# A change to a kernel

A Trainium2 kernel in Tile for eight cores. Each change is traced through the code before it is run; then its result is given, and at the end why.

## The inputs

From the reference program:

~~~python
kernel_name = 'mk_adj_preln_d2_adj_r2_1636cf'
~~~

The reference program's inputs, by name, type and shape, before any split over the cores:

~~~text
x: bfloat16 [4096, 128]
adj: bfloat16 [4096, 4096]
L0_gnn_embed: bfloat16 [128, 128]
L0_gnn_layer: bfloat16 [256, 128]
L0_gnn_embed_bias: bfloat16 [128]
L0_gnn_layer_bias: bfloat16 [128]
L1_gnn_weight: bfloat16 [128, 128]
L1_gnn_bias: bfloat16 [128]
~~~

## The kernel

This version passes the check below.

~~~python
import contextlib
import ml_dtypes
import numpy as np
import concourse.bass as bass
from concourse import mybir
F32 = mybir.dt.float32
BF16 = mybir.dt.bfloat16
U16 = mybir.dt.uint16
I32 = mybir.dt.int32
U32 = mybir.dt.uint32
AF = mybir.ActivationFunctionType
OP = mybir.AluOpType
AX = mybir.AxisListType
GROUPS = [list(range(8))]
LN_EPS = 1e-5
EPS = 1e-7
MAX_TANH = float(np.float32(1.0 - 1e-6))
MAX_TANH2 = float(np.float32(np.float64(np.float32(1.0 - 1e-6)) ** 2))
STEP = 640.0
BIG = 262144.0
SIGN = 32768.0
TINY = 1e-30
NEG_MIN = float(np.finfo(np.float32).min)
def input_shard_spec():
    c8 = ("core_a", "core_b", "hbm")
    return {"x": (c8, None), "adj": (c8, None)}
def bq(ap, n=128):
    return ap.unsqueeze(2).to_broadcast([128, 4, n])
def bf2(ap):
    return ap.unsqueeze(1).to_broadcast([128, 2, 4])
def bf(ap):
    return ap.unsqueeze(1).to_broadcast([128, 4, ap.shape[-1]])
def kernel(tc, ins, outs):
    nc = tc.nc
    V, S, G, T = nc.vector, nc.scalar, nc.gpsimd, nc.tensor
    x, adj = ins["x"], ins["adj"]
    out = outs[0]
    bf16 = ml_dtypes.bfloat16
    ident_np = np.eye(128, dtype=np.float32)
    tri_np = np.triu(np.full((128, 128), STEP, np.float32), 1) + BIG * ident_np
    const_d = nc.inline_tensor(np.concatenate([ident_np, tri_np], axis=1).astype(bf16), name="const_mats")
    p = np.arange(128)
    digit_np = np.where(p[:, None] // 16 == np.arange(8)[None, :], (p % 16 + 1)[:, None], 0)
    before_np = (p[:, None] < p[None, :]).astype(np.float32)
    limit_np = np.tile(np.repeat([32, 128, 256, 384], 4), (128, 1))
    slot_np = (4 + p[:, None] // 32 == np.arange(8)[None, :]).astype(np.float32)
    const2_np = np.concatenate([digit_np, before_np, np.ones((128, 128)), limit_np, slot_np], axis=1)
    count_d = nc.inline_tensor(np.tile(np.arange(1, 385), (128, 1)).astype(np.uint16), name="const_count")
    const2_d = nc.inline_tensor(const2_np.astype(np.float32).astype(bf16), name="const_rank")
    tab = nc.dram_tensor("pool_table", [4097, 128], BF16)
    with contextlib.ExitStack() as st:
        pool = st.enter_context(tc.sbuf_pool(name="sb", bufs=1))
        rot = st.enter_context(tc.sbuf_pool(name="rot", bufs=3))
        mkp = st.enter_context(tc.sbuf_pool(name="mkp", bufs=8))
        ps = st.enter_context(tc.psum_pool(name="ps", bufs=1))
        def sb(name, shape, dt=F32):
            return pool.tile(shape, dt, name=name)
        xs = sb("xs", [128, 4, 128], BF16)
        nc.sync.dma_start(out=xs[:], in_=x[:, :].rearrange("(p q) f -> p q f", q=4))
        cm = sb("cm", [128, 256], BF16)
        nc.scalar.dma_start(out=cm[:], in_=const_d[:, :])
        ident, tri = cm[:, 0:128], cm[:, 128:256]
        we = sb("we", [128, 128], BF16)
        nc.scalar.dma_start(out=we[:], in_=ins["L0_gnn_embed"][:, :])
        b1 = sb("b1", [128, 128], BF16)
        G.dma_start(out=b1[:], in_=ins["L0_gnn_embed_bias"][:].partition_broadcast(128))
        an = [pool.tile([128, 4, 512], BF16, tag=f"an{c}", name=f"an{c}") for c in range(8)]
        adjr = adj[:, :].rearrange("(p q) j -> p q j", q=4)
        for c in range(8):
            nc.sync.dma_start(out=an[c][:], in_=adjr[:, :, c * 512 : (c + 1) * 512])
        wl = sb("wl", [128, 2, 128], BF16)
        G.dma_start(out=wl[:], in_=ins["L0_gnn_layer"][:, :].rearrange("(c k) f -> k c f", c=2))
        b2 = sb("b2", [128, 128], BF16)
        G.dma_start(out=b2[:], in_=ins["L0_gnn_layer_bias"][:].partition_broadcast(128))
        b3 = sb("b3", [128, 1], BF16)
        wg = sb("wg", [128, 128], BF16)
        cm2 = sb("cm2", [128, 288], BF16)
        digit, before, ones2 = cm2[:, 0:8], cm2[:, 8:136], cm2[:, 136:264]
        limit, slot = cm2[:, 264:280], cm2[:, 280:288]
        count = sb("count", [128, 384], U16)
        ones = sb("ones", [128, 1], BF16)
        V.memset(ones[:], 1.0)
        hot = sb("hot", [128, 1])
        V.memset(hot[:], 0.5)
        ex = sb("ex", [128, 4])
        V.memset(ex[:], -0.5)
        nbig = sb("nbig", [128, 1])
        V.memset(nbig[:], -(BIG - SIGN))
        zrow = sb("zrow", [1, 128], BF16)
        V.memset(zrow[:], 0.0)
        accw = sb("accw", [128, 1024], BF16)
        accd = sb("accd", [128, 512], BF16)
        V.memset(accw[:], 0.0)
        V.memset(accd[:], 0.0)
        at = sb("at", [128, 32, 512], BF16)
        w16 = sb("w16", [128, 32, 512], U16)
        uid = [0]
        def sc(shape=(128, 4)):
            uid[0] += 1
            return pool.tile(list(shape), F32, name=f"sc{uid[0]}")
        def tt(in0, in1, op, shape=(128, 4)):
            o = sc(shape)
            V.tensor_tensor(out=o[:], in0=in0, in1=in1, op=op)
            return o
        def ts(in0, s1, op0, s2=None, op1=None):
            o = sc()
            if op1 is None:
                V.tensor_scalar(out=o[:], in0=in0, scalar1=s1, scalar2=None, op0=op0)
            else:
                V.tensor_scalar(out=o[:], in0=in0, scalar1=s1, scalar2=s2, op0=op0, op1=op1)
            return o
        def stt(in0, s, in1, op0, op1):
            o = sc()
            V.scalar_tensor_tensor(out=o[:], in0=in0, scalar=s, in1=in1, op0=op0, op1=op1)
            return o
        def rowstats(src, mv, q):
            st6 = sc((128, 6))
            V.bn_stats(out=st6[:], in_=src)
            V.bn_aggr(out=mv[:, q], in_=st6[:])
        def rowstats4(srcs, mv):
            st6 = sc((128, 4, 6))
            for q in range(4):
                V.bn_stats(out=st6[:, q], in_=srcs[q])
            for q in range(4):
                V.bn_aggr(out=mv[:, q], in_=st6[:, q])
        def gather(tags, name, srcs):
            dsts = [pool.tile([128, 8, 256], BF16, tag=tags[k], name=f"{name}_{k}") for k in range(2)]
            with tc.collective(replica_groups=GROUPS, shared_outs=[d[:] for d in dsts], sems=2) as cc:
                incs = [
                    cc.remote_dma_broadcast_einops(dsts[k][:], srcs[k][:].rearrange("p q f -> p (q f)"), remote_sem=cc.sems[k], repeat="R p f -> S p R f")
                    for k in range(2)
                ]
                for k in range(2):
                    cc.wait_inc(cc.sems[k], incs[k], acquire=[dsts[k][:]])
            return dsts
        half_tiles = [4 * r + q for half in range(2) for r in range(8) for q in (2 * half, 2 * half + 1)]
        def block(gs, t):
            r, q = divmod(t, 4)
            return gs[q // 2][:, r, (q % 2) * 128 : (q % 2 + 1) * 128]
        def bias_col(w, b, name):
            junk = pool.tile([128, 128], F32, tag="jk", name=name + "_j")
            col = sb(name + "_c", [128, 1])
            V.scalar_tensor_tensor(out=junk[:], in0=w, scalar=1.0, in1=b[:], op0=OP.mult, op1=OP.mult, accum_out=col[:])
            colb = sb(name + "_cb", [128, 1], BF16)
            V.tensor_copy(out=colb[:], in_=col[:])
            return colb
        def sumsq(b, name):
            junk = pool.tile([128, 128], F32, tag="jk", name=name + "_j")
            col = sb(name, [128, 1])
            V.scalar_tensor_tensor(out=junk[:], in0=b[:], scalar=1.0, in1=b[:], op0=OP.mult, op1=OP.mult, accum_out=col[:])
            colp = sb(name + "p", [128, 1])
            V.tensor_scalar(out=colp[:], in0=col[:], scalar1=1.0, scalar2=None, op0=OP.add)
            return col, colp
        def warm(func):
            junk = sc((128, 1))
            S.activation(junk[:], hot[:], func)
        tr_count = [0]
        def at_tr(n, _=None):
            r, u = divmod(n, 2)
            tag = "tp" if tr_count[0] % 5 in (0, 3) else "xr"
            tr_count[0] += 1
            tpa = ps.tile([128, 1024], BF16, tag=tag, bufs=2 if tag == "tp" else 3, name="tpa")
            for v in range(2):
                for q in range(4):
                    src = an[r][:, q].rearrange("p (k s) -> p s k", s=4)[:, 2 * u + v]
                    T.transpose(tpa[:, v * 512 + q * 128 : v * 512 + (q + 1) * 128], src, ident)
            return tpa
        def at_ev(n, tpa, eng):
            dst = at[:, 2 * n : 2 * n + 2].rearrange("p t i -> p (t i)")
            if eng == "a":
                S.copy(dst, tpa[:])
            else:
                V.tensor_copy(out=dst, in_=tpa[:])
        smc = ps.tile([128, 256], F32, tag="sm", bufs=1, name="smc")
        cnt = smc[:, 16:144].rearrange("p (q t) -> p q t", q=4)
        mks = {}
        def mask(r):
            mk = mkp.tile([128, 4, 512], BF16, name="mk")
            V.tensor_scalar(
                out=mk[:].rearrange("p t i -> p (t i)"),
                in0=at[:, 4 * r : 4 * r + 4].rearrange("p t i -> p (t i)"),
                scalar1=0.0, scalar2=None, op0=OP.not_equal,
            )
            mks[r] = mk
        xrs = {}
        def rank_mm(t):
            mk = mks[t // 4]
            xr = ps.tile([128, 512], F32, tag="xr", bufs=3, name="xr")
            T.matmul(xr[:], lhsT=tri, rhs=mk[:, t % 4], start=True, stop=True)
            for q in range(4):
                T.matmul(cnt[:, q, t : t + 1], lhsT=mk[:, t % 4, q * 128 : (q + 1) * 128], rhs=ones[:], start=True, stop=True)
            xrs[t] = xr
        def rank_ev(t, eng):
            xr = xrs.pop(t)
            if eng == "a":
                S.activation(w16[:, t], xr[:], AF.Relu, bias=nbig[:])
            else:
                V.tensor_scalar(out=w16[:, t], in0=xr[:], scalar1=BIG - SIGN, scalar2=0.0, op0=OP.subtract, op1=OP.max)
        m1 = {}
        def first_mask(r):
            m1[r] = pool.tile([128, 4, 512], BF16, tag=f"an{r}", name=f"m1_{r}")
            V.tensor_scalar(
                out=m1[r][:].rearrange("p t i -> p (t i)"),
                in0=w16[:, 4 * r : 4 * r + 4].rearrange("p t i -> p (t i)"),
                scalar1=SIGN, scalar2=None, op0=OP.is_equal,
            )
        cds_ps = []
        def codes(t):
            if not cds_ps:
                for k in range(2):
                    cds_ps.append(ps.tile([128, 2, 256], F32, tag="tp", bufs=2, name=f"cd{k}"))
            r, qj = divmod(t, 4)
            for q in range(4):
                dst = cds_ps[q // 2][:, q % 2].rearrange("p (r o s) -> p r o s", r=8, s=4)[:, r, :, qj]
                T.matmul(dst, lhsT=w16[:, t, q * 128 : (q + 1) * 128].bitcast(BF16), rhs=digit, start=True, stop=True)
        queue = list(range(32))
        order = []
        def fill_mm(k=1):
            for _ in range(k):
                if queue:
                    t = queue.pop(0)
                    rank_mm(t)
                    order.append(t)
        pending_codes = []
        def fill_ev(eng):
            if order:
                t = order.pop(0)
                rank_ev(t, eng)
                pending_codes.append(t)
        def fill_codes(keep=2):
            while len(pending_codes) > keep:
                codes(pending_codes.pop(0))
        PE, ACT, DVE = mybir.EngineType.PE, mybir.EngineType.Activation, mybir.EngineType.DVE
        with tc.manual_schedule(engines={PE, ACT, DVE, mybir.EngineType.Pool}):
            warm(AF.Ln)
            h = sb("h", [128, 4, 128], BF16)
            sqj = sb("sqj", [128, 4, 128])
            mv, s2u, gg, rs, rs2 = sc((128, 4, 2)), sc(), sc(), sc(), sc()
            rowstats4([xs[:, q] for q in range(4)], mv)
            for q in range(4):
                V.tensor_scalar(out=h[:, q], in0=xs[:, q], scalar1=mv[:, q, 0:1], scalar2=0.0, op0=OP.subtract, op1=OP.max)
                S.activation(sqj[:, q], h[:, q], AF.Square, accum_out=s2u[:, q : q + 1])
            vpe = ts(mv[:, :, 1], LN_EPS, OP.add)
            tp = ps.tile([128, 512], BF16, tag="acc", bufs=1, name="tp")
            for q in range(4):
                T.transpose(tp[:, q * 128 : (q + 1) * 128], h[:, q], ident)
            hT = pool.tile([128, 512], BF16, tag="hT", name="hT")
            V.tensor_copy(out=hT[:], in_=tp[:])
            V.reciprocal(rs2[:], vpe[:])
            junk = ps.tile([128, 512], F32, tag="acc", bufs=1, name="junk")
            def keep_warm(k):
                for _ in range(k):
                    T.matmul(junk[:, 0:256], lhsT=ident, rhs=cm[:, 0:256], start=True, stop=True)
            g = ps.tile([128, 4, 128], F32, tag="w", bufs=1, name="g")
            for q in range(4):
                T.matmul(g[:, q], lhsT=hT[:, q * 128 : (q + 1) * 128], rhs=we[:], start=True, stop=True)
            ta0 = at_tr(0)
            ta1 = at_tr(1)
            s2h = tt(s2u[:], rs2[:], OP.mult)
            lo = ts(s2h[:], EPS * EPS, OP.max)
            cl = ts(s2h[:], EPS * EPS, OP.max, MAX_TANH2, OP.min)
            rn, l1, l2 = sc(), sc(), sc()
            G.tensor_tensor(out=rn[:], in0=lo[:], in1=ex[:], op=OP.pow)
            G.tensor_tensor(out=rs[:], in0=vpe[:], in1=ex[:], op=OP.pow)
            for q in range(4):
                S.activation(sqj[:, q], g[:, q], AF.Square, accum_out=gg[:, q : q + 1])
            at_ev(0, ta0, "v")
            eb = bias_col(we[:], b1, "eb")
            y1, y1p = sumsq(b1, "y1")
            for q in range(4):
                T.matmul(smc[:, q : q + 1], lhsT=hT[:, q * 128 : (q + 1) * 128], rhs=eb[:], start=True, stop=True)
            ta2 = at_tr(2)
            keep_warm(3)
            S.activation(l2[:], cl[:], AF.Ln, bias=1.0, scale=-1.0)
            ggc = ts(gg[:], TINY, OP.max)
            rgg = sc()
            G.tensor_tensor(out=rgg[:], in0=ggc[:], in1=ex[:], op=OP.pow)
            n = stt(rn[:], 1.0 / MAX_TANH, cl[:], OP.max, OP.mult)
            S.activation(l1[:], n[:], AF.Ln, bias=1.0)
            warm(AF.Tanh)
            kr = tt(rn[:], rs[:], OP.mult)
            kg = tt(kr[:], ggc[:], OP.mult)
            gbs = sc()
            V.tensor_copy(out=gbs[:], in_=smc[:, 0:4])
            ta = stt(l2[:], -0.5, l1[:], OP.mult, OP.add)
            tk = tt(ta[:], kg[:], OP.mult)
            at_ev(1, ta1, "v")
            ta3 = at_tr(3)
            keep_warm(3)
            nv = tt(tk[:], rgg[:], OP.mult)
            th = sc()
            S.activation(th[:], nv[:], AF.Tanh)
            warm(AF.Ln)
            at_ev(2, ta2, "a")
            ta4 = at_tr(4)
            keep_warm(8)
            ta5 = at_tr(5)
            keep_warm(8)
            ta6 = at_tr(6)
            keep_warm(8)
            ta7 = at_tr(7)
            keep_warm(8)
            def mob(th, rgg, gb, y2, y2p):
                s = tt(th[:], rgg[:], OP.mult)
                x2 = tt(th[:], th[:], OP.mult)
                a0 = stt(s[:], 2.0, gb[:], OP.mult, OP.mult)
                den = stt(x2[:], y2[:], a0[:], OP.mult, OP.add)
                be = ts(x2[:], -1.0, OP.mult, 1.0, OP.add)
                dc = ts(den[:], 1.0, OP.add, EPS, OP.max)
                a1 = ts(a0[:], y2p[:], OP.add)
                rd = sc()
                V.reciprocal(rd[:], dc[:])
                al = tt(s[:], a1[:], OP.mult)
                return al, be, rd, den, a1, x2
            al, be, rd, den, a1, x2 = mob(th, rgg, gbs, y1, y1p)
            q1 = stt(x2[:], -1.0, a1[:], OP.add, OP.add)
            qd = stt(den[:], 1.0, q1[:], OP.add, OP.mult)
            r2 = tt(rd[:], rd[:], OP.mult)
            w2 = tt(qd[:], r2[:], OP.mult)
            low = ts(w2[:], EPS * EPS, OP.max)
            clw = ts(w2[:], EPS * EPS, OP.max, MAX_TANH2, OP.min)
            rnw, l1w, l2w = sc(), sc(), sc()
            G.tensor_tensor(out=rnw[:], in0=low[:], in1=ex[:], op=OP.pow)
            t1 = pool.tile([128, 4, 128], F32, tag="t1", name="t1")
            t2 = pool.tile([128, 4, 128], F32, tag="t2", name="t2")
            for q in (2, 3):
                S.activation(t2[:, q], b1[:], AF.Copy, scale=be[:, q : q + 1])
            S.activation(l2w[:], clw[:], AF.Ln, bias=1.0, scale=-1.0)
            for q in range(4):
                if q < 2:
                    V.tensor_scalar(out=t2[:, q], in0=b1[:], scalar1=be[:, q : q + 1], scalar2=None, op0=OP.mult)
                V.scalar_tensor_tensor(out=t1[:, q], in0=g[:, q], scalar=al[:, q : q + 1], in1=t2[:, q], op0=OP.mult, op1=OP.add)
            nw = stt(rnw[:], 1.0 / MAX_TANH, clw[:], OP.max, OP.mult)
            S.activation(l1w[:], nw[:], AF.Ln, bias=1.0)
            rl0 = tt(rd[:], rnw[:], OP.mult)
            tw = stt(l2w[:], -0.5, l1w[:], OP.mult, OP.add)
            rl = tt(rl0[:], tw[:], OP.mult)
            v0 = [pool.tile([128, 2, 128], BF16, tag=f"v0_{k}", name=f"v0_{k}") for k in range(2)]
            for q in range(4):
                if q % 2:
                    S.activation(v0[q // 2][:, q % 2], t1[:, q], AF.Copy, scale=rl[:, q : q + 1])
                else:
                    V.tensor_scalar(out=v0[q // 2][:, q % 2], in0=t1[:, q], scalar1=rl[:, q : q + 1], scalar2=None, op0=OP.mult)
            g0 = gather(("ga0", "ga1"), "g0", v0)
            G.dma_start(out=b3[:], in_=ins["L1_gnn_bias"][:].unsqueeze(1))
            G.dma_start(out=cm2[:], in_=const2_d[:, :])
            G.dma_start(out=wg[:], in_=ins["L1_gnn_weight"][:, :])
            G.dma_start(out=count[:], in_=count_d[:, :])
            G.dma_start(out=tab[0:1, :], in_=zrow[:])
            mt = ps.tile([128, 512], F32, tag="acc", bufs=1, name="mt")
            ahead = [3, 4, 5, 6, 7]
            tas = dict(zip(ahead, (ta3, ta4, ta5, ta6, ta7)))
            waiting = [8, 10, 12, 14, 9, 11, 13, 15]
            steps = ahead + waiting
            for k, n in enumerate(steps[:9]):
                at_ev(n, tas.pop(n), "a" if k % 5 in (1, 3) else "v")
                if waiting:
                    m = waiting.pop(0)
                    tas[m] = at_tr(m)
            l1b = bias_col(wl[:, 0], b2, "l1b")
            l2b = bias_col(wl[:, 1], b2, "l2b")
            y2, y2p = sumsq(b2, "y2")
            hq1 = sb("hq1", [128, 4, 128])
            ss1 = sc()
            rest = steps[9:]
            for k, t in enumerate(half_tiles):
                T.matmul(mt[:], lhsT=block(g0, t), rhs=at[:, t], start=(k == 0), stop=(k == 31))
                if k in (1, 4, 7, 10) and rest:
                    n = rest.pop(0)
                    at_ev(n, tas.pop(n), "a" if len(rest) % 2 else "v")
                if k == 12:
                    for r in range(8):
                        mask(r)
                if k == 14:
                    for q in range(4):
                        T.matmul(smc[:, 4 + q : 5 + q], lhsT=hT[:, q * 128 : (q + 1) * 128], rhs=l1b[:], start=True, stop=True)
                    hq1p = ps.tile([128, 4, 128], F32, tag="w", bufs=1, name="hq1p")
                    for q in range(4):
                        T.matmul(hq1p[:, q], lhsT=hT[:, q * 128 : (q + 1) * 128], rhs=wl[:, 0], start=True, stop=True)
                    for q in range(4):
                        S.activation(hq1[:, q], hq1p[:, q], AF.Copy, scale=rs[:, q : q + 1])
                    warm(AF.Tanh)
                if 16 <= k <= 27 and k % 2 == 0:
                    fill_mm()
                    fill_ev("a")
            gl1 = tt(smc[:, 4:8], rs[:], OP.mult)
            mT = pool.tile([128, 512], BF16, tag="mT", name="mT")
            msq = pool.tile([128, 512], BF16, tag="msq", name="msq")
            S.activation(msq[:], mt[:], AF.Square)
            S.copy(mT[:], mt[:])
            for q in range(4):
                T.matmul(smc[:, 8 + q : 9 + q], lhsT=msq[:, q * 128 : (q + 1) * 128], rhs=ones[:], start=True, stop=True)
            mc = ts(smc[:, 8:12], TINY, OP.max)
            rm = sc()
            G.tensor_tensor(out=rm[:], in0=mc[:], in1=ex[:], op=OP.pow)
            mq = ps.tile([128, 4, 128], F32, tag="w", bufs=1, name="mq")
            for q in range(4):
                T.matmul(mq[:, q], lhsT=mT[:, q * 128 : (q + 1) * 128], rhs=wl[:, 1], start=True, stop=True)
            for q in range(4):
                T.matmul(smc[:, 12 + q : 13 + q], lhsT=mT[:, q * 128 : (q + 1) * 128], rhs=l2b[:], start=True, stop=True)
            rootm = tt(mc[:], rm[:], OP.mult)
            thm = sc()
            S.activation(thm[:], rootm[:], AF.Tanh)
            warm(AF.Ln)
            th2 = tt(thm[:], thm[:], OP.mult)
            ram = tt(thm[:], rm[:], OP.mult)
            nc2 = tt(th2[:], s2h[:], OP.add)
            gb2 = tt(smc[:, 12:16], ram[:], OP.mult)
            fill_mm(3)
            loc = ts(nc2[:], EPS * EPS, OP.max)
            clc = ts(nc2[:], EPS * EPS, OP.max, MAX_TANH2, OP.min)
            rnc, l1c, l2c = sc(), sc(), sc()
            G.tensor_tensor(out=rnc[:], in0=loc[:], in1=ex[:], op=OP.pow)
            S.activation(l2c[:], clc[:], AF.Ln, bias=1.0, scale=-1.0)
            t1 = pool.tile([128, 4, 128], F32, tag="t1", name="t1b")
            t2 = pool.tile([128, 4, 128], F32, tag="t2", name="t2b")
            qv = sb("qv", [128, 4, 128])
            gg2 = sc()
            for q in range(4):
                V.scalar_tensor_tensor(out=qv[:, q], in0=mq[:, q], scalar=ram[:, q : q + 1], in1=hq1[:, q], op0=OP.mult, op1=OP.add)
            for q in range(4):
                V.scalar_tensor_tensor(out=t1[:, q], in0=qv[:, q], scalar=1.0, in1=qv[:, q], op0=OP.mult, op1=OP.mult, accum_out=gg2[:, q : q + 1])
                if q == 1:
                    ncl = stt(rnc[:], 1.0 / MAX_TANH, clc[:], OP.max, OP.mult)
            S.activation(l1c[:], ncl[:], AF.Ln, bias=1.0)
            warm(AF.Tanh)
            ggq = ts(gg2[:], TINY, OP.max)
            rgq = sc()
            G.tensor_tensor(out=rgq[:], in0=ggq[:], in1=ex[:], op=OP.pow)
            gb2 = tt(gb2[:], gl1[:], OP.add)
            kc = tt(rnc[:], ggq[:], OP.mult)
            tcn = stt(l2c[:], -0.5, l1c[:], OP.mult, OP.add)
            tkc = tt(tcn[:], kc[:], OP.mult)
            nv2 = tt(tkc[:], rgq[:], OP.mult)
            thq = sc()
            S.activation(thq[:], nv2[:], AF.Tanh)
            fill_ev("a")
            al2, be2, rd2, _, _, _ = mob(thq, rgq, gb2, y2, y2p)
            for q in range(4):
                S.activation(t2[:, q], b2[:], AF.Copy, scale=be2[:, q : q + 1])
            for k in range(8):
                fill_ev("a")
                fill_codes(1)
                fill_mm()
            x1 = sb("x1", [128, 4, 128])
            h1 = [pool.tile([128, 2, 128], BF16, tag=f"v0_{k}", name=f"h1_{k}") for k in range(2)]
            mv1 = sc((128, 4, 2))
            for q in range(4):
                V.scalar_tensor_tensor(out=t1[:, q], in0=qv[:, q], scalar=al2[:, q : q + 1], in1=t2[:, q], op0=OP.mult, op1=OP.add)
            for q in range(4):
                V.scalar_tensor_tensor(out=x1[:, q], in0=t1[:, q], scalar=rd2[:, q : q + 1], in1=xs[:, q], op0=OP.mult, op1=OP.add)
            rowstats4([x1[:, q] for q in range(4)], mv1)
            vpe1 = ts(mv1[:, :, 1], LN_EPS, OP.add)
            rs1 = sc()
            G.tensor_tensor(out=rs1[:], in0=vpe1[:], in1=ex[:], op=OP.pow)
            for q in range(4):
                V.tensor_scalar(out=t1[:, q], in0=x1[:, q], scalar1=mv1[:, q, 0:1], scalar2=0.0, op0=OP.subtract, op1=OP.max)
            for q in range(4):
                V.tensor_scalar(out=h1[q // 2][:, q % 2], in0=t1[:, q], scalar1=rs1[:, q : q + 1], scalar2=None, op0=OP.mult)
            g1 = gather(("gb0", "gb1"), "g1", h1)
            k = 0
            while queue or order:
                fill_ev("v" if k % 2 else "a")
                k += 1
                fill_codes()
                fill_mm()
            fill_codes(0)
            ut = ps.tile([128, 512], F32, tag="acc", bufs=1, name="ut")
            for k, t in enumerate(half_tiles):
                T.matmul(ut[:], lhsT=block(g1, t), rhs=at[:, t], start=(k == 0), stop=(k == 31))
            cds = pool.tile([128, 4, 256], F32, tag="cds", name="cds")
            S.activation(cds[:, 0:2], cds_ps[0][:], AF.Copy, scale=-(2.0**122))
            S.activation(cds[:, 2:4], cds_ps[1][:], AF.Copy, scale=-(2.0**122))
            cmx = sb("cmx", [128, 4, 32])
            V.tensor_copy(out=cmx[:], in_=cnt)
            some = sb("some", [128, 4, 32])
            V.tensor_scalar(out=some[:], in0=cmx[:], scalar1=1.0, scalar2=None, op0=OP.min)
            deg, nonempty = sc(), sc()
            V.tensor_reduce(out=deg[:], in_=cmx[:], axis=AX.X, op=OP.add)
            V.tensor_reduce(out=nonempty[:], in_=some[:], axis=AX.X, op=OP.add)
            mx1 = sc((128, 1))
            V.tensor_reduce(out=mx1[:], in_=cmx[:], axis=AX.XY, op=OP.max)
            mx8 = sb("mx8", [128, 32])
            ix8 = sb("ix8", [128, 32], U32)
            for q in range(4):
                V.max(out=mx8[:, q * 8 : q * 8 + 8], in_=cds[:, q])
            for q in range(4):
                V.max_index(out=ix8[:, q * 8 : q * 8 + 8], in_max=mx8[:, q * 8 : q * 8 + 8], in_values=cds[:, q])
            mi = sb("mi", [128, 32], I32)
            V.tensor_copy(out=mi[:], in_=mx8[:])
            ix3 = sb("ix3", [128, 32], U32)
            V.tensor_scalar(out=ix3[:], in0=ix8[:], scalar1=3, scalar2=None, op0=OP.bitwise_and)
            base = sb("base", [128, 32])
            V.tensor_scalar(out=base[:], in0=ix8[:], scalar1=16.0, scalar2=-3.0, op0=OP.mult, op1=OP.add)
            dg = sb("dg", [128, 5, 32], I32)
            for k in range(5):
                V.tensor_scalar(out=dg[:, k], in0=mi[:], scalar1=5 * k, scalar2=31, op0=OP.logical_shift_right, op1=OP.bitwise_and)
            V.scalar_tensor_tensor(out=base[:], in0=ix3[:], scalar=-15.0, in1=base[:], op0=OP.mult, op1=OP.add)
            cand = sb("cand", [128, 5, 32])
            V.scalar_tensor_tensor(out=cand[:], in0=dg[:], scalar=4.0, in1=base[:].unsqueeze(1).to_broadcast([128, 5, 32]), op0=OP.mult, op1=OP.add)
            V.scalar_tensor_tensor(out=cand[:], in0=dg[:], scalar=0.0, in1=cand[:], op0=OP.is_gt, op1=OP.mult)
            J = sb("J", [128, 4, 8])
            for q in range(4):
                V.max(out=J[:, q], in_=cand[:, :, q * 8 : q * 8 + 8])
            has = sb("has", [128, 4, 8])
            V.tensor_scalar(out=has[:], in0=J[:], scalar1=0.0, scalar2=None, op0=OP.is_gt)
            ind = sb("ind", [128, 4, 4], BF16)
            V.tensor_copy(out=ind[:, 0], in_=has[:, :, 4])
            for k, (lo_, hi_) in enumerate(((2, 4), (1, 2), (0, 1))):
                V.tensor_tensor(out=ind[:, k + 1], in0=has[:, :, lo_], in1=has[:, :, hi_], op=OP.subtract)
            jh = sb("jh", [128, 4, 2, 8], BF16)
            V.tensor_copy(out=jh[:, :, 0], in_=J[:])
            V.tensor_tensor(out=jh[:, :, 1], in0=J[:], in1=jh[:, :, 0], op=OP.subtract)
            b3f = sb("b3f", [128, 1])
            V.tensor_copy(out=b3f[:], in_=b3[:])
            for r in range(4):
                first_mask(r)
            degb = ts(deg[:], 0.0, OP.is_equal, NEG_MIN, OP.mult)
            x1d = sb("x1d", [128, 4, 128])
            V.tensor_tensor(out=x1d[:], in0=x1[:], in1=bq(degb[:]), op=OP.add)
            uT = pool.tile([128, 512], BF16, tag="mT", name="uT")
            pT = pool.tile([128, 512], BF16, tag="msq", name="pT")
            pr = [sb(f"pr{k}", [128, 256], BF16) for k in range(2)]
            prw = pool.tile([128, 512], BF16, tag="hT", name="prw")
            zps, pts = [], []
            for hf in range(2):
                hs = slice(hf * 256, (hf + 1) * 256)
                S.copy(uT[:, hs], ut[:, hs])
                zp = ps.tile([128, 256], F32, tag="w" if hf == 0 else "xr", bufs=1 if hf == 0 else 3, name="zp")
                T.matmul(zp[:], lhsT=wg[:], rhs=uT[:, hs], start=True, stop=True)
                if hf == 0:
                    V.tensor_scalar(out=pT[:, hs], in0=zp[:], scalar1=b3f[:], scalar2=0.0, op0=OP.add, op1=OP.max)
                else:
                    S.activation(pT[:, hs], zp[:], AF.Relu, bias=b3f[:])
            for hf in range(2):
                pt = ps.tile([128, 256], BF16, tag="xr", bufs=3, name="pt")
                for q in range(2):
                    T.transpose(pt[:, q * 128 : (q + 1) * 128], pT[:, hf * 256 + q * 128 : hf * 256 + (q + 1) * 128], ident)
                if hf == 0:
                    V.tensor_copy(out=pr[0][:], in_=pt[:])
                    V.tensor_copy(out=prw[:, 0:256], in_=pr[0][:])
                else:
                    S.copy(pr[1][:], pt[:])
                    S.copy(prw[:, 256:512], pr[1][:])
            table = tab[1:4097, :].rearrange("(R p q) f -> p R (q f)", R=8, q=4)
            g2 = [pool.tile([128, 8, 256], BF16, tag=f"ga{k}", name=f"g2_{k}") for k in range(2)]
            with tc.collective(replica_groups=GROUPS, shared_outs=[g2[0][:], table, g2[1][:]], sems=3) as cc:
                incs = []
                for dst, src, sem in ((g2[0][:], pr[0][:], 0), (table, prw[:], 1), (g2[1][:], pr[1][:], 2)):
                    incs.append(cc.remote_dma_broadcast_einops(dst, src, remote_sem=cc.sems[sem], repeat="R p f -> S p R f"))
                for dst, sem in ((g2[0][:], 0), (table, 1), (g2[1][:], 2)):
                    cc.wait_inc(cc.sems[sem], incs[sem], acquire=[dst])
            pos = smc[:, 144:160]
            indf = ind[:].rearrange("p c q -> p (c q)")
            T.matmul(pos, lhsT=before, rhs=indf, start=True, stop=False)
            for k in range(15):
                T.matmul(smc[:, 145 + k : 160], lhsT=ones2, rhs=indf[:, k : k + 1].to_broadcast([128, 15 - k]), start=False, stop=(k == 14))
            later = tt(deg[:], nonempty[:], OP.subtract)
            found = sc()
            V.tensor_reduce(out=found[:], in_=has[:], axis=AX.X, op=OP.add)
            pp = sc((128, 16))
            V.scalar_tensor_tensor(out=pp[:], in0=pos, scalar=1.0, in1=indf, op0=OP.add, op1=OP.mult)
            pe = sc()
            V.tensor_reduce(out=pe[:], in_=pp[:].rearrange("p (c q) -> p q c", c=4), axis=AX.X, op=OP.add)
            fl = sb("fl", [128, 25])
            V.tensor_tensor(out=fl[:, 9:25], in0=pp[:], in1=limit, op=OP.is_gt)
            X = sb("X", [128, 4, 384], BF16)
            for q in range(4):
                V.tensor_scalar(out=X[:, q], in0=count[:], scalar1=pe[:, q : q + 1], scalar2=None, op0=OP.is_equal)
            V.tensor_tensor(out=fl[:, 0:4], in0=found[:], in1=later[:], op=OP.not_equal)
            V.tensor_scalar(out=fl[:, 4:8], in0=mx8[:].rearrange("p (q k) -> p q k", q=4)[:, :, 0], scalar1=float(2**24), scalar2=None, op0=OP.is_ge)
            V.tensor_scalar(out=fl[:, 8:9], in0=mx1[:], scalar1=6.0, scalar2=None, op0=OP.is_gt)
            f1b = sb("f1b", [128, 1], BF16)
            V.tensor_reduce(out=f1b[:], in_=fl[:], axis=AX.X, op=OP.max)
            XP = sb("XP", [128, 4, 4, 32], BF16)
            V.tensor_copy(out=XP[:], in_=X[:, :, 0:32].unsqueeze(2).to_broadcast([128, 4, 4, 32]))
            jc = smc[:, 160:224].rearrange("p (e k) -> p e k", e=4)
            for e in range(4):
                for q in range(4):
                    lhsT = X[:, q, e * 128 : (e + 1) * 128] if e < 3 else XP[:, q].rearrange("p s e -> p (s e)")
                    T.matmul(jc[:, e], lhsT=lhsT, rhs=jh[:, q].rearrange("p a k -> p (a k)"), start=(q == 0), stop=(q == 3))
            T.matmul(smc[:, 224:225], lhsT=ones2, rhs=f1b[:], start=True, stop=True)
            jcs = sc((128, 4, 16))
            V.tensor_copy(out=jcs[:], in_=jc)
            okb = sc((128, 1))
            V.tensor_scalar(out=okb[:], in0=smc[:, 224:225], scalar1=0.0, scalar2=None, op0=OP.is_equal)
            V.tensor_tensor(out=jcs[:, :, 0:8], in0=jcs[:, :, 0:8], in1=jcs[:, :, 8:16], op=OP.add)
            idxc = sb("idxc", [128, 3, 8], I32)
            idxp = sb("idxp", [128, 1], I32)
            jsel = sc((128, 8))
            jsum = sc((128, 1))
            V.scalar_tensor_tensor(out=jsel[:], in0=jcs[:, 3, 0:8], scalar=okb[:], in1=slot, op0=OP.mult, op1=OP.mult, accum_out=jsum[:])
            V.tensor_scalar(out=idxc[:], in0=jcs[:, 0:3, 0:8], scalar1=okb[:], scalar2=None, op0=OP.mult)
            V.tensor_copy(out=idxp[:], in_=jsum[:])
            nok = sc((128, 1))
            V.tensor_scalar(out=nok[:], in0=okb[:], scalar1=-1.0, scalar2=1.0, op0=OP.mult, op1=OP.add)
            mx1b = sb("mx1b", [128, 1], BF16)
            V.tensor_tensor(out=mx1b[:], in0=mx1[:], in1=nok[:], op=OP.mult)
            def fetch(name, idx):
                dst = sb(name, [128, 128], BF16)
                G.indirect_dma_start(out=dst[:], out_offset=None, in_=tab[:, :], in_offset=bass.IndirectOffsetOnAxis(ap=idx, axis=0))
                return dst
            gp = fetch("gp", idxp[:])
            ga = [fetch(f"fa{k}", idxc[:, 0, k : k + 1]) for k in range(4)]
            gb = [fetch(f"fb{k}", idxc[:, 1, k : k + 1]) for k in range(2)]
            gd = fetch("fd", idxc[:, 2, 0:1])
            XT = sb("XT", [128, 3, 512], BF16)
            for e in range(3):
                xtp = ps.tile([128, 512], BF16, tag="xr", bufs=3, name="xtp")
                for q in range(4):
                    T.transpose(xtp[:, q * 128 : (q + 1) * 128], X[:, q, e * 128 : (e + 1) * 128], ident)
                S.copy(XT[:, e], xtp[:])
            mxt = ps.tile([1, 128], BF16, tag="acc", bufs=1, name="mxt")
            T.transpose(mxt[:], mx1b[:], ident)
            mxi = sb("mxi", [1, 1], I32)
            V.tensor_reduce(out=mxi[:], in_=mxt[:], axis=AX.X, op=OP.max)
            for r in range(4, 8):
                first_mask(r)
            def first_mm(t, tag, bufs):
                w = ps.tile([128, 512], F32, tag=tag, bufs=bufs, name="pw")
                r, q = divmod(t, 4)
                T.matmul(w[:], lhsT=g2[q // 2][:, r, (q % 2) * 128 : (q % 2 + 1) * 128], rhs=m1[r][:, q], start=True, stop=True)
                return w
            def direct(w):
                V.tensor_tensor(out=accd[:], in0=w[:], in1=accd[:], op=OP.max)
            for k in range(0, 32, 8):
                grp = half_tiles[k : k + 8]
                if k == 16:
                    gpt = ps.tile([128, 128], BF16, tag="acc", bufs=1, name="gpt")
                    T.transpose(gpt[:], gp[:], ident)
                if k == 24:
                    gpb = ps.tile([32, 128], BF16, tag="acc", bufs=1, name="gpb")
                    T.transpose(gpb[:], gpm[:], ident)
                for j in range(3):
                    cp = rot.tile([128, 1024], BF16, tag="cp", name="cp")
                    for v in range(2):
                        w = first_mm(grp[2 * j + v], "xr", 3)
                        S.copy(cp[:, v * 512 : (v + 1) * 512], w[:])
                    V.tensor_tensor(out=accw[:], in0=cp[:], in1=accw[:], op=OP.max)
                    if j < 2:
                        direct(first_mm(grp[6 + j], "tp", 2))
                if k == 16:
                    gpm = sb("gpm", [128, 32], BF16)
                    V.tensor_reduce(out=gpm[:], in_=gpt[:].rearrange("f (s e) -> f e s", s=4), axis=AX.X, op=OP.max)
                    V.tensor_tensor(out=ga[0][:], in0=ga[0][:], in1=ga[1][:], op=OP.max)
                    V.tensor_tensor(out=ga[2][:], in0=ga[2][:], in1=ga[3][:], op=OP.max)
                    V.tensor_tensor(out=gb[0][:], in0=gb[0][:], in1=gb[1][:], op=OP.max)
                    V.tensor_tensor(out=ga[0][:], in0=ga[0][:], in1=ga[2][:], op=OP.max)
                if k == 24:
                    V.tensor_tensor(out=ga[0][0:32], in0=gpb[:], in1=ga[0][0:32], op=OP.max)
                    V.tensor_tensor(out=accd[:], in0=accw[:, 0:512], in1=accd[:], op=OP.max)
            et = ps.tile([128, 512], F32, tag="w", bufs=1, name="et")
            for e, src in enumerate((gb[0], gd, ga[0])):
                T.matmul(et[:], lhsT=src[:], rhs=XT[:, (1, 2, 0)[e]], start=(e == 0), stop=(e == 2))
            V.tensor_tensor(out=accd[:], in0=accw[:, 512:1024], in1=accd[:], op=OP.max)
            direct(et)
        thr = sb("thr", [128, 1])
        V.memset(thr[:], SIGN + STEP)
        nmax = nc.values_load(mxi[0:1, 0:1], min_val=0, max_val=128)
        with tc.If(nmax > 1):
            with tc.For_i(1, nmax, 1):
                for t in range(32):
                    mr = rot.tile([128, 512], BF16, tag="cp", name="mr")
                    V.tensor_scalar(out=mr[:], in0=w16[:, t], scalar1=thr[:], scalar2=None, op0=OP.is_equal)
                    w = ps.tile([128, 512], F32, tag="xr", bufs=3, name="pw2")
                    T.matmul(w[:], lhsT=block(g2, t), rhs=mr[:], start=True, stop=True)
                    V.tensor_tensor(out=accd[:], in0=w[:], in1=accd[:], op=OP.max)
                V.tensor_scalar(out=thr[:], in0=thr[:], scalar1=STEP, scalar2=None, op0=OP.add)
        outr = out[:, :].rearrange("(r p q) f -> p r q f", r=8, q=4)
        ogs = []
        os_ = []
        for hf in range(2):
            fp = ps.tile([128, 2, 128], BF16, tag="tp", bufs=2, name="fp")
            for q in range(2):
                T.transpose(fp[:, q], accd[:, (2 * hf + q) * 128 : (2 * hf + q + 1) * 128], ident)
            o = sb(f"o{hf}", [128, 2, 128], BF16)
            V.tensor_tensor(out=o[:], in0=fp[:], in1=x1d[:, 2 * hf : 2 * hf + 2], op=OP.add)
            os_.append(o)
            ogs.append(pool.tile([128, 8, 256], BF16, tag=("gb0", "gb1")[hf], name=f"og{hf}"))
        with tc.collective(replica_groups=GROUPS, shared_outs=[ogs[0][:], ogs[1][:]], sems=2) as cc:
            incs = [
                cc.remote_dma_broadcast_einops(ogs[k][:], os_[k][:].rearrange("p q f -> p (q f)"), remote_sem=cc.sems[k], repeat="R p f -> S p R f")
                for k in range(2)
            ]
            for k in range(2):
                cc.wait_inc(cc.sems[k], incs[k], acquire=[ogs[k][:]])
        for hf in range(2):
            nc.sync.dma_start(out=outr[:, :, 2 * hf : 2 * hf + 2], in_=ogs[hf][:].rearrange("p r (q f) -> p r q f", q=2))
~~~

## The check

Each version is built for the chip and then run in the instruction-level simulator with its race detector on. The run must end, and the outputs must be finite and agree with the reference within bounds. A version can fail by a data race, a semaphore race, a deadlock, NaN or inf, wrong values, a read of memory that it has not written, or a refusal by the build. The simulator fills memory that was never written with NaN and refuses most reads of bytes that still belong to an earlier tile. Tile gives a tile its slot at its first write; tiles of one tag take their slots in the order in which the code first writes them, while other ready work may be reordered; a deadlock over slots is found when the kernel is built.

## Change 1, to the kernel above

~~~diff
--- before.py
+++ after.py
@@ -78,8 +78,9 @@
         digit, before, ones2 = cm2[:, 0:8], cm2[:, 8:136], cm2[:, 136:264]
         limit, slot = cm2[:, 264:280], cm2[:, 280:288]
         count = sb("count", [128, 384], U16)
-        ones = sb("ones", [128, 1], BF16)
-        V.memset(ones[:], 1.0)
+        ones16 = sb("ones16", [128, 16], BF16)
+        V.memset(ones16[:], 1.0)
+        ones = ones16[:, 0:1]
         hot = sb("hot", [128, 1])
         V.memset(hot[:], 0.5)
         ex = sb("ex", [128, 4])
@@ -183,12 +184,13 @@
             )
             mks[r] = mk
         xrs = {}
-        def rank_mm(t):
+        def rank_mm(t, tag="xr"):
             mk = mks[t // 4]
-            xr = ps.tile([128, 512], F32, tag="xr", bufs=3, name="xr")
+            xr = ps.tile([128, 512], F32, tag=tag, bufs=3 if tag == "xr" else 1, name="xr")
             T.matmul(xr[:], lhsT=tri, rhs=mk[:, t % 4], start=True, stop=True)
             for q in range(4):
-                T.matmul(cnt[:, q, t : t + 1], lhsT=mk[:, t % 4, q * 128 : (q + 1) * 128], rhs=ones[:], start=True, stop=True)
+                n = min(16, 32 - t)
+                T.matmul(cnt[:, q, t : t + n], lhsT=mk[:, t % 4, q * 128 : (q + 1) * 128], rhs=ones16[:, 0:n], start=True, stop=True)
             xrs[t] = xr
         def rank_ev(t, eng):
             xr = xrs.pop(t)
@@ -215,11 +217,11 @@
                 T.matmul(dst, lhsT=w16[:, t, q * 128 : (q + 1) * 128].bitcast(BF16), rhs=digit, start=True, stop=True)
         queue = list(range(32))
         order = []
-        def fill_mm(k=1):
+        def fill_mm(k=1, tag="xr"):
             for _ in range(k):
                 if queue:
                     t = queue.pop(0)
-                    rank_mm(t)
+                    rank_mm(t, tag)
                     order.append(t)
         pending_codes = []
         def fill_ev(eng):
@@ -357,6 +359,12 @@
                 if waiting:
                     m = waiting.pop(0)
                     tas[m] = at_tr(m)
+                if k == 0:
+                    mask(0)
+                    mask(1)
+                if k in (2, 4, 6, 8):
+                    fill_mm(1, "w")
+                    fill_ev("a")
             l1b = bias_col(wl[:, 0], b2, "l1b")
             l2b = bias_col(wl[:, 1], b2, "l2b")
             y2, y2p = sumsq(b2, "y2")
@@ -369,7 +377,7 @@
                     n = rest.pop(0)
                     at_ev(n, tas.pop(n), "a" if len(rest) % 2 else "v")
                 if k == 12:
-                    for r in range(8):
+                    for r in range(2, 8):
                         mask(r)
                 if k == 14:
                     for q in range(4):
@@ -380,16 +388,18 @@
                     for q in range(4):
                         S.activation(hq1[:, q], hq1p[:, q], AF.Copy, scale=rs[:, q : q + 1])
                     warm(AF.Tanh)
-                if 16 <= k <= 27 and k % 2 == 0:
+                if k in (18, 20, 22, 24):
                     fill_mm()
                     fill_ev("a")
+            fill_mm()
             gl1 = tt(smc[:, 4:8], rs[:], OP.mult)
             mT = pool.tile([128, 512], BF16, tag="mT", name="mT")
             msq = pool.tile([128, 512], BF16, tag="msq", name="msq")
             S.activation(msq[:], mt[:], AF.Square)
             S.copy(mT[:], mt[:])
-            for q in range(4):
-                T.matmul(smc[:, 8 + q : 9 + q], lhsT=msq[:, q * 128 : (q + 1) * 128], rhs=ones[:], start=True, stop=True)
+            fill_ev("a")
+            for q in range(4):
+                T.matmul(smc[:, 8 + q : 9 + q], lhsT=msq[:, q * 128 : (q + 1) * 128], rhs=ones, start=True, stop=True)
             mc = ts(smc[:, 8:12], TINY, OP.max)
             rm = sc()
             G.tensor_tensor(out=rm[:], in0=mc[:], in1=ex[:], op=OP.pow)
@@ -398,6 +408,10 @@
                 T.matmul(mq[:, q], lhsT=mT[:, q * 128 : (q + 1) * 128], rhs=wl[:, 1], start=True, stop=True)
             for q in range(4):
                 T.matmul(smc[:, 12 + q : 13 + q], lhsT=mT[:, q * 128 : (q + 1) * 128], rhs=l2b[:], start=True, stop=True)
+            fill_mm(1)
+            fill_ev("a")
+            fill_mm(2)
+            fill_codes(0)
             rootm = tt(mc[:], rm[:], OP.mult)
             thm = sc()
             S.activation(thm[:], rootm[:], AF.Tanh)
@@ -406,12 +420,14 @@
             ram = tt(thm[:], rm[:], OP.mult)
             nc2 = tt(th2[:], s2h[:], OP.add)
             gb2 = tt(smc[:, 12:16], ram[:], OP.mult)
-            fill_mm(3)
             loc = ts(nc2[:], EPS * EPS, OP.max)
             clc = ts(nc2[:], EPS * EPS, OP.max, MAX_TANH2, OP.min)
             rnc, l1c, l2c = sc(), sc(), sc()
             G.tensor_tensor(out=rnc[:], in0=loc[:], in1=ex[:], op=OP.pow)
             S.activation(l2c[:], clc[:], AF.Ln, bias=1.0, scale=-1.0)
+            fill_ev("a")
+            fill_mm(1)
+            fill_codes(0)
             t1 = pool.tile([128, 4, 128], F32, tag="t1", name="t1b")
             t2 = pool.tile([128, 4, 128], F32, tag="t2", name="t2b")
             qv = sb("qv", [128, 4, 128])
@@ -429,8 +445,12 @@
             G.tensor_tensor(out=rgq[:], in0=ggq[:], in1=ex[:], op=OP.pow)
             gb2 = tt(gb2[:], gl1[:], OP.add)
             kc = tt(rnc[:], ggq[:], OP.mult)
+            fill_ev("a")
             tcn = stt(l2c[:], -0.5, l1c[:], OP.mult, OP.add)
             tkc = tt(tcn[:], kc[:], OP.mult)
+            fill_ev("v")
+            fill_mm(2)
+            fill_codes(0)
             nv2 = tt(tkc[:], rgq[:], OP.mult)
             thq = sc()
             S.activation(thq[:], nv2[:], AF.Tanh)
@@ -439,9 +459,9 @@
             for q in range(4):
                 S.activation(t2[:, q], b2[:], AF.Copy, scale=be2[:, q : q + 1])
             for k in range(8):
+                fill_mm()
                 fill_ev("a")
                 fill_codes(1)
-                fill_mm()
             x1 = sb("x1", [128, 4, 128])
             h1 = [pool.tile([128, 2, 128], BF16, tag=f"v0_{k}", name=f"h1_{k}") for k in range(2)]
             mv1 = sc((128, 4, 2))
@@ -460,10 +480,10 @@
             g1 = gather(("gb0", "gb1"), "g1", h1)
             k = 0
             while queue or order:
+                fill_mm()
                 fill_ev("v" if k % 2 else "a")
                 k += 1
                 fill_codes()
-                fill_mm()
             fill_codes(0)
             ut = ps.tile([128, 512], F32, tag="acc", bufs=1, name="ut")
             for k, t in enumerate(half_tiles):
@@ -628,9 +648,6 @@
                 if k == 16:
                     gpt = ps.tile([128, 128], BF16, tag="acc", bufs=1, name="gpt")
                     T.transpose(gpt[:], gp[:], ident)
-                if k == 24:
-                    gpb = ps.tile([32, 128], BF16, tag="acc", bufs=1, name="gpb")
-                    T.transpose(gpb[:], gpm[:], ident)
                 for j in range(3):
                     cp = rot.tile([128, 1024], BF16, tag="cp", name="cp")
                     for v in range(2):
@@ -646,9 +663,10 @@
                     V.tensor_tensor(out=ga[2][:], in0=ga[2][:], in1=ga[3][:], op=OP.max)
                     V.tensor_tensor(out=gb[0][:], in0=gb[0][:], in1=gb[1][:], op=OP.max)
                     V.tensor_tensor(out=ga[0][:], in0=ga[0][:], in1=ga[2][:], op=OP.max)
-                if k == 24:
-                    V.tensor_tensor(out=ga[0][0:32], in0=gpb[:], in1=ga[0][0:32], op=OP.max)
-                    V.tensor_tensor(out=accd[:], in0=accw[:, 0:512], in1=accd[:], op=OP.max)
+            gpb = ps.tile([32, 128], BF16, tag="acc", bufs=1, name="gpb")
+            T.transpose(gpb[:], gpm[:], ident)
+            V.tensor_tensor(out=accd[:], in0=accw[:, 0:512], in1=accd[:], op=OP.max)
+            V.tensor_tensor(out=ga[0][0:32], in0=gpb[:], in1=ga[0][0:32], op=OP.max)
             et = ps.tile([128, 512], F32, tag="w", bufs=1, name="et")
             for e, src in enumerate((gb[0], gd, ga[0])):
                 T.matmul(et[:], lhsT=src[:], rhs=XT[:, (1, 2, 0)[e]], start=(e == 0), stop=(e == 2))
~~~

### Trace

1. Hunks in order.
 - `ones16` [128,16] replaces `ones`; `ones` is now a one-column slice.
 - `rank_mm` takes a tag ("xr" or "w"); its count matmuls write up to 16 columns of `cnt` in the `smc` bank.
 - `fill_mm` passes the tag on.
 - In the `steps[:9]` loop, `mask(0)` and `mask(1)` come at k=0, and four fills on tag "w" at k=2,4,6,8.
 - The k=12 masks become 2..7, and the loop fills move to k=18,20,22,24.
 - Fills, evictions and `fill_codes(0)` are spread through the second layer; the later loops fill before they evict.
 - The `gpb` transpose and the last `accd`/`ga[0]` maxima move behind the k loop.

2. Names. The old uses of `ones[:]` are in `rank_mm` (now `ones16[:, 0:n]`) and in the `msq` matmul (now `ones`, already an access pattern). `V.memset(ones16[:], 1.0)` writes all 16 columns ahead of both. `n` inside `rank_mm` is local, so the outer `n` is untouched. The tile's own data grows by 30 bytes per partition.

3. Count columns: does the wide write spoil neighbours? t=0 gives n=16 and writes columns 0..15; t=1 writes 1..16; t=15 writes 15..30; t=16 writes 16..31; t=17 has n=15; t=31 has n=1. Row q never spills, since t+n ≤ 32, and the whole `cnt` stays in `smc` 16..143, clear of 0..15 and of `pos` at 144. Column t is written by t'=t-15..t, and the true one must be last. `queue.pop(0)` hands out t in ascending order, the PE is under `manual_schedule`, and the Trainium skill's TensorE page states that matmuls start and complete in program order. Each has `start=True`, so it overwrites and does not add. The final column t holds count t. All four q and every t are run before `V.tensor_copy(out=cmx[:], in_=cnt)`.

4. Does `start=True` in `smc` break an open group? The zero region is the whole bank, but only bits are cleared, not data, as the PSUM page says. The other `smc` outputs live then (0..15) are single start/stop matmuls. The accumulating `pos` and `jc` come after the last `rank_mm`. No partial sum is at risk.

5. PE writes against DVE reads of `smc`: the added `fill_mm()` before `gl1`, and `fill_mm(1)`, `fill_mm(2)` between `mc` and `gb2`, put PE writes near DVE reads of the same bank. All are accesses to the one tile `smc`, and Tile serialises two engines on one bank of a tensor. The order is program order, with no backward edge.

6. Early masks: is `at` written? `mask(0)` reads tiles 0..3 (n=0,1), `mask(1)` tiles 4..7 (n=2,3). `at_ev(0)`, `at_ev(1)`, `at_ev(2)` stand earlier; `steps[0]` is 3, and `at_ev(3,…)` runs at the top of the k=0 trip, before the masks. Masks 2..7 at k=12 follow the last `rest.pop` at k=10. `mkp` has 8 slots for 8 masks, each made once.

7. Tag "w", one slot: order is `g`, xr for t=0..3, `hq1p`, `mq`, `zp`, `et`. The last readers of `g` are the `t1` operations, ahead of `gather("g0")`. At k=2 t=0 is written and `fill_ev("a")` pops and reads it at once; likewise 1, 2 and 3 at k=4, 6, 8. `hq1p` at k=14 follows t=3's Relu on ACT. Each release stands before the next first write, so no slot cycle forms. The tile is [128,512] F32, one bank; the tags still sum to 2+3+1+1+1 = 8 banks.

8. Tag "xr", three slots. All 16 `at_tr` tiles are evicted by k=10 and the first xr rank is at k=18. The loop handles t=4..7, each evicted at once, using `mks[1]`. Then `fill_mm()` does 8, evicted behind `S.copy(mT…)`. Next 9 is filled and evicted, 10 and 11 are filled. Evict 10, fill 12 (held: 11,12). Evict 11 on ACT and 12 on DVE, fill 13,14. The existing `fill_ev("a")` takes 13. The loop of eight starts by filling 15 with 14 held, evicts 14, and ends having filled 22 and evicted 21. The `while` fills 23, evicts 22, and so on; after 31 it only evicts. At most two tiles are outstanding, below three. `xrs.pop(t)` always finds its t.

9. Codes moved early: `fill_codes(0)` after the `mq` block runs codes 0..9. Their `w16[:, t]` have been written by `rank_ev`. `digit` lies in `cm2`, whose `G.dma_start(out=cm2[:]…)` precedes it in the text, so the read waits on that load. Is "tp" free? The `at_tr` tiles on "tp" were evicted by k=10, and no other tile takes "tp" until `first_mm`, after the two `cds` activations read `cds_ps`. Thus `cd0` and `cd1` merely live longer. `dst` columns are distinct per (q,r,qj), and the last `fill_codes(0)` drains all 32.

10. Engine order with the added ACT work: an early Relu waits for PE rank matmuls, which wait for DVE `mask(0)`, which waits for `at_ev(3)`; that is "v" at k=0 and needs only `ta3`. Nothing in that chain needs `g0`. Relu's operands (`nbig`, a PSUM input, U16 SBUF output) are legal as the ACT form, and `fill_ev("v")` uses the subtract/max form with immediates.

11. Moved `gpb`: `gpm` is reduced in the k=16 trip, so the transpose after the k=24 trip finds it written. Slot "acc" held `gpt`, whose only reader is that reduction. The first-half `accd` max now follows the loop, after the last `accw` update of k=24, exactly where its value is complete. `ga[0]` has been merged at k=16, gets the gpb max, and only then feeds the last `et` matmul. The second half of `accw` is merged afterwards. No maximum is lost or doubled.

12. Weighing. The riskiest new access is the 16-column overwrite of `cnt`, closed by `queue.pop(0)` together with PE program order; next is the reuse of "w", closed by the `fill_ev("a")` directly after each `fill_mm(1, "w")`. No fault was found, and the version is expected to pass.

Verdict before the run: it passes the check (chance of passing: 91 in 100).

### Result

The version passed the check.

## Why change 1 passed

A near version deadlocked:

~~~text
concourse.bass_interp.DeadlockException: Deadlock detected!
Tile xr_503 (needed by I-504, InstMatmult from kernel.py::190) is waiting for a slot of tag 'xr' (without tag= or offset=, a tile's tag is its name) of pool 'ps' (bufs=3); all of that tag's slots are held by tpa_457, tpa_484, tpa_494.
If the tiles on a line above must be live at the same time, raise bufs= for their tag or give some of them another tag.
Core 0, ins I-505, InstMatmult from kernel.py::193 deadlocked waiting for instruction I-504, InstMatmult from kernel.py::190 to start in instruction I-505
[cut]
~~~

From that version to this one:

~~~diff
--- before.py
+++ after.py
@@ -185,7 +185,7 @@
             mks[r] = mk
         xrs = {}
-        def rank_mm(t):
+        def rank_mm(t, tag="xr"):
             mk = mks[t // 4]
-            xr = ps.tile([128, 512], F32, tag="xr", bufs=3, name="xr")
+            xr = ps.tile([128, 512], F32, tag=tag, bufs=3 if tag == "xr" else 1, name="xr")
             T.matmul(xr[:], lhsT=tri, rhs=mk[:, t % 4], start=True, stop=True)
             for q in range(4):
@@ -218,9 +218,9 @@
         queue = list(range(32))
         order = []
-        def fill_mm(k=1):
+        def fill_mm(k=1, tag="xr"):
             for _ in range(k):
                 if queue:
                     t = queue.pop(0)
-                    rank_mm(t)
+                    rank_mm(t, tag)
                     order.append(t)
         pending_codes = []
@@ -364,5 +364,5 @@
                     mask(1)
                 if k in (2, 4, 6, 8):
-                    fill_mm()
+                    fill_mm(1, "w")
                     fill_ev("a")
             l1b = bias_col(wl[:, 0], b2, "l1b")
~~~

The easiest place to break is the early fills in the `steps[:9]` loop, where transposes still wait for eviction. The line that keeps it right is `fill_mm(1, "w")`.

In the near version these fills took "xr" slots. The trip k=2 got through: `at_ev(7)` on DVE could free a slot. At k=4 the three slots hold the transposes n=10, 14 and 9, as counting instructions between tpa_457, tpa_484, tpa_494 and xr_503 confirms. They are evicted at k=6, at k=8 and from `rest`, all with engine "a". But `fill_ev("a")` for t=1 stands ahead of them on ACT. It waits for the rank matmul I-504, which waits for one of those slots. I-505 is the count matmul behind it on PE.

With tag "w", t=1 needs only the slot that t=0 held, and the `fill_ev("a")` of k=2 frees it earlier on the same queue. The first "w" tile, `g`, is last read before the first gather. The transposes on "xr" then meet only each other, and each slot is freed by an earlier `at_ev`.

The deciding rule, in-order engines under `manual_schedule` and a slot freed only after its last reader, is shown by the code and the message.

On a chip. No chip run of this version is shown, and a pass in the simulator leaves that open.

The trace in hindsight. The forecast was right. Step 7 decided it: it follows the one "w" slot through `g`, t=0 to 3 and `hq1p`, each release ahead of the next first write. Step 8 completes it: all transposes are evicted by k=10, and the first rank tile on "xr" comes at k=18, with at most two outstanding. Steps 3 and 10 close the overlapping counts and the ACT order. The pass settles, for the checker, the overlapping `cnt` writes, the early codes and the moved `gpb`. The trace did not ask what "xr" would have done in those four early fills; the near version answers that.

To carry over. When work is moved early onto in-order engines, list which tiles hold its tag's slots at that trip and on which queue each is evicted. If every eviction stands behind the moved work's own reader on one queue, it deadlocks.
